# A change to a kernel

A Trainium2 kernel in raw Bass. Each change is traced through the code before it is run; then its result is given, and at the end why.

## The inputs

From the reference program:

~~~python
kernel_name = 'mk_decoder_postln_d1_seqx_r8_868f24'
~~~

The reference program's inputs, by name, type and shape:

~~~text
x: float32 [128, 64, 128]
ctx_1024: float32 [128, 64, 128]
L0_attn_q_proj: float32 [128, 128]
L0_attn_k_proj: float32 [128, 128]
L0_attn_v_proj: float32 [128, 128]
L0_attn_o_proj: float32 [128, 128]
L0_xattn_W_Q: float32 [16, 128, 8]
L0_xattn_W_K: float32 [16, 128, 8]
L0_xattn_W_V: float32 [16, 128, 8]
L0_xattn_g_w: float32 [128, 128]
L0_xattn_g_b: float32 [128]
L0_xattn_out_w: float32 [128, 128]
L0_xattn_out_b: float32 [128]
L0_ffn_expert_sel: float32 [32, 128]
L0_ffn_keys: float32 [32, 128, 64]
L0_ffn_values: float32 [32, 64, 128]
~~~

## The kernel

This version passes the check below. Parts that the changes do not touch are left out, as marked.

~~~python
import concourse.bass as bass
from concourse import mybir
from contextlib import ExitStack
def decoder_layer(nc: bass.Bass, x, ctx_in, q_proj, k_proj, v_proj, o_proj, W_Q, W_K, W_V, g_w, g_b,
                  out_w, out_b, expert_sel, keys, values, consts, out):
    f32, f32r = mybir.dt.float32, mybir.dt.float32r
    ALU = mybir.AluOpType
    ACT = mybir.ActivationFunctionType
    AX = mybir.AxisListType
    BATCH, S, D = x.shape
    H, _, HD = W_Q.shape
    E, _, F = keys.shape
    P = 128
    TOK = 512
    TILES = BATCH * S // TOK
    PAIRS = TOK // P
    SEQS = TOK // S
    QUADS = 4
    BLOCKS = E * F // P
    TOP = 4
    GATE_PARTS = (0, 2, 4, 8)
    MAX8 = 8
    SCALE = float(HD) ** -0.5
# ... lines 24 to 26 left out
    gate_rows = nc.dram_tensor("gate_rows", (E, TOK), f32, kind="Internal").ap()
    stack = ExitStack()
    with stack:
        def sb(name, shape, dtype=f32):
            return stack.enter_context(nc.sbuf_tensor(name, shape, dtype))
        def ps(name):
            return stack.enter_context(nc.psum_tensor(name, [P, 512], f32))
        def sem(name):
            return stack.enter_context(nc.semaphore(name))
        const = sb("const", [P, consts.shape[1]])
        col = [0]
        def part(n):
            col[0] += n
            return const[:, col[0] - n:col[0]]
        ident = part(P)
# ... lines 42 to 44 left out
        q_cos, q_sin, k_cos, k_sin = part(S), part(S), part(S), part(S)
# ... lines 46 to 50 left out
        wqT, wkT, wvT, woT, wgT, wouT, selT = (wT[:, n, :] for n in range(7))
        wq2, wk2, wv2 = sb("wq2", [P, P]), sb("wk2", [P, P]), sb("wv2", [P, P])
        wq2r, wk2r = sb("wq2r", [P, P]), sb("wk2r", [P, P])
# ... lines 54 to 71 left out
        x1_tok, x1T = sb("x1_tok", [P, PAIRS, D]), sb("x1T", [P, TOK])
        c_tok, cT = sb("c_tok", [P, PAIRS, D]), sb("cT", [P, TOK])
        x1b_tok = sb("x1b_tok", [P, PAIRS, D])
        k2c, k2s, q2c, q2s = sb("k2c", [P, TOK]), sb("k2s", [P, TOK]), sb("q2c", [P, TOK]), sb("q2s", [P, TOK])
# ... lines 76 to 82 left out
        x2_tok, x2T = sb("x2_tok", [P, PAIRS, D]), sb("x2T", [P, TOK])
        x2T_hi, x2T_lo = sb("x2T_hi", [P, TOK], f32r), sb("x2T_lo", [P, TOK], f32r)
        sel_e, sel_d = sb("sel_e", [P, PAIRS, E]), sb("sel_d", [P, PAIRS, E])
# ... lines 86 to 90 left out
        x2c_tok = sb("x2c_tok", [P, PAIRS, D])
        hidden = [sb(f"hidden{n}", [P, TOK]) for n in range(2)]
        yT, out_tok = sb("yT", [P, TOK]), sb("out_tok", [P, PAIRS, D])
        h_tok = [sb(f"h{n}_tok", [P, PAIRS, D]) for n in range(3)]
# ... lines 95 to 99 left out
        A = [ps("attn0"), ps("attn1")]
        R = [ps("ret0"), ps("ret1")]
        M = ps("third")
        HB = [ps("hid0"), ps("hid1")]
        Y = ps("expert_sum")
# ... lines 105 to 110 left out
        pe_xT, pe_k, pe_q, xT_set, kT_set, qT_set = (sem(n) for n in (
            "pe_xT", "pe_k", "pe_q", "xT_set", "kT_set", "qT_set"))
# ... lines 113 to 119 left out
        pe_cT, cT_set, x1b_set, pe_k2, k2_set, pe_q2, q2_set = (sem(n) for n in (
            "pe_cT", "cT_set", "x1b_set", "pe_k2", "k2_set", "pe_q2", "q2_set"))
        k2_mul, q2_mul, q2_exp_set, pe_v2, v2_set = (sem(n) for n in (
            "k2_mul", "q2_mul", "q2_exp_set", "pe_v2", "v2_set"))
# ... lines 124 to 129 left out
        pe_out, pe_x2T, x2T_set, pe_sel, sel_exp, sel_add, sel_inv = (sem(n) for n in (
            "pe_out", "pe_x2T", "x2T_set", "pe_sel", "sel_exp", "sel_add", "sel_inv"))
# ... lines 132 to 135 left out
        keys_split, x2T_split = sem("keys_split"), sem("x2T_split")
        x2c_set, pe_hid, hid_set, pe_y, yT_set, pe_ytok = (sem(n) for n in (
            "x2c_set", "pe_hid", "hid_set", "pe_y", "yT_set", "pe_ytok"))
        h_set = [sem(f"h{n}_set") for n in range(3)]
        st_set, mo_set = [sem(f"st{n}_set") for n in range(3)], [sem(f"mo{n}_set") for n in range(3)]
        ln_set, rs_set = [sem(f"ln{n}_set") for n in range(3)], [sem(f"rs{n}_set") for n in range(3)]
        x1_set, x2_set, out_set = sem("x1_set"), sem("x2_set"), sem("out_set")
        stored = sem("stored")
        block = stack.enter_context(nc.Block())
        def over_tiles(engine, turn):
            turn(0, None, None, None)
            turn(1, 0, None, None)
            turn(2, 1, 0, None)
            with engine.Fori(3, TILES) as i:
                turn(i, i - 1, i - 2, i - 3)
            turn(None, TILES - 1, TILES - 2, TILES - 3)
            turn(None, None, TILES - 1, TILES - 2)
            turn(None, None, None, TILES - 1)
        def after(engine, semaphore, value):
            if not isinstance(value, int) or value > 0:
                engine.wait_ge(semaphore, value)
        def wait_apart(engine, fixed, count, semaphore, value):
            engine.wait_ge(fixed, count)
            engine.wait_ge(semaphore, value)
        FILL = [("pair0", "scores", 0), ("pair0", "sims", 0), ("pair0", "ret", 0), ("pair0", "weighted", 2),
                ("pair1", "scores", 1), ("pair1", "sims", 1), ("pair1", "ret", 1), ("pair1", "weighted", 0),
                ("pair2", "scores", 1), ("pair2", "sims", 1), ("pair2", "ret", 1), ("pair2", "weighted", 1),
                ("pair3", "scores", 1), ("pair3", "sims", 1), ("pair3", "ret", 1), ("pair3", "weighted", 0),
                ("joint", "begin", 1), ("joint", "inverse", 1), ("joint", "project", 1), ("joint", "variance", 1)]
        assert sum(n for _, _, n in FILL) == BLOCKS
        def blocks_at(part_, step):
            at = 0
            for p_, s_, n in FILL:
                if (p_, s_) == (part_, step):
                    return range(at, at + n)
                at += n
        @block.sync
        def _(sp):
            sp.sem_inc(stored, 16)
            sp.dma_start(const[:, :], consts).then_inc(consts_in, 16)
            sp.dma_start(x_tok[:, :, :], x_tiles[0]).then_inc(x_in, 16)
            for n, w in enumerate((q_proj, k_proj, v_proj, o_proj, g_w, out_w)):
# ... lines 178 to 189 left out
            def turn(a, t, f, g, more_x=True, more_c=True):
# ... lines 191 to 193 left out
                if a is not None and more_x:
                    sp.wait_ge(pe_xT, a + 1)
                    sp.wait_ge(xr_set, a + 1)
                    sp.dma_start(x_tok[:, :, :], x_tiles[a + 1]).then_inc(x_in, 16)
                if f is not None:
                    sp.wait_ge(gatesT_set, f + 1)
                    sp.dma_start(gate_rows.rearrange("e (c p) -> c e p", c=PAIRS),
                                 gatesT[:, :]).then_inc(gates_out, 16)
                    sp.wait_ge(gates_out, 16 * f + 16)
                    rows = gate_rows.rearrange("(b two) t -> two b t", two=2)
                    for n, k in enumerate(GATE_PARTS):
                        end = (GATE_PARTS + (BLOCKS,))[n + 1]
                        for half in range(2):
                            sp.dma_start(gate_bc[F * half:F * half + F, k:end, :],
                                         rows[half:half + 1, k:end].broadcast_to([F, end - k, TOK])
                                         ).then_inc(gates_in[n], 16)
                if g is not None:
                    sp.wait_ge(out_set, 4 * g + 4)
                    sp.dma_start(out_tiles[g], out_tok[:, :, :]).then_inc(stored, 16)
            turn(0, None, None, None)
            turn(1, 0, None, None)
# ... lines 215 to 223 left out
        def _(pe):
# ... lines 225 to 229 left out
            def turned(dst, tok):
                for c in range(PAIRS):
                    last = tr(dst[:, c * P:(c + 1) * P], tok[:, c, :], ident)
                return last
            def token_values(src, w, dst):
                for c in range(PAIRS):
                    last = mm(dst[:, c * P:(c + 1) * P], src[:, c * P:(c + 1) * P], w, start=True, stop=True)
                return last
            def weighted_values(p, weights, dst):
                for b in range(2):
                    for e in range(2):
                        for q in range(QUADS):
                            last = mm(dst[32 * q:32 * q + 32, b * S:(b + 1) * S],
                                      v_pad[:, b, p * QUADS + q, 2 * e:2 * e + 2, :],
                                      weights(b, 2 * q + e), start=(e == 0), stop=(e == 1))
                return last
            def retained_values(p, dst):
                for q in range(2):
                    for head in range(4):
                        for half in range(2):
                            last = mm(dst[64 * half:64 * half + 64, q * S:(q + 1) * S],
                                      v2_pad[:, p, 2 * half + q, head * 64:head * 64 + 64],
                                      simT[half][:, (4 * q + head) * S:(4 * q + head + 1) * S],
                                      start=(head == 0), stop=(head == 3))
                return last
            def hidden_of(f, k):
                if k == 0:
                    pe.wait_ge(h_set[2], f + 1)
                    pe.wait_ge(x2T_split, 2 * f + 2)
                if k == 1:
                    pe.wait_ge(gatesT_set, f + 1)
                if k >= 2:
                    pe.wait_ge(hid_set, 16 * f + k - 1)
                hi, lo = keys_hi[:, k * P:(k + 1) * P], keys_lo[:, k * P:(k + 1) * P]
                mm(HB[k % 2][:, :], hi, x2T_hi[:, :], start=True, stop=False)
                mm(HB[k % 2][:, :], hi, x2T_lo[:, :], start=False, stop=False)
                mm(HB[k % 2][:, :], lo, x2T_hi[:, :], start=False, stop=True).then_inc(pe_hid, 1)
            def to_experts(f, k):
                if k >= 1:
                    hidden_of(f, k)
                    from_experts(f, k - 1)
            def from_experts(f, k):
                if k == 0:
                    pe.wait_ge(yT_set, f + 1)
                pe.wait_ge(hid_set, 16 * f + k + 1)
                mm(Y[:, :], vals_sb[:, k, :], hidden[k % 2][:, :],
                   start=(k == 0), stop=(k == BLOCKS - 1)).then_inc(pe_y, 1)
            def turn(a, t, f, g):
                def fill(part_, step):
                    tile = g if part_ == "joint" else f
                    if tile is not None:
                        for k in blocks_at(part_, step):
                            to_experts(tile, k)
# ... lines 283 to 289 left out
                if t is not None:
                    pe.wait_ge(attnT_set, t + 1)
                    pe.wait_ge(raw_set, 4 * t + 4)
                    for c in range(PAIRS):
                        last = mm(A[0][:, c * P:(c + 1) * P], attnT[:, c * P:(c + 1) * P], woT,
                                  start=True, stop=True)
                    last.then_inc(pe_o, 1)
                fill("joint", "project")
                if f is not None:
                    pe.wait_ge(sq_set, f + 1)
                    mm(R[1][:, :], head_mean, ret_sq[:, :], start=True, stop=True).then_inc(pe_var, 1)
                fill("joint", "variance")
                if a is not None:
                    pe.wait_ge(x_in, 16 * a + 16)
                    after(pe, h_set[0], a)
                    turned(A[0], x_tok).then_inc(pe_xT, 1)
                if g is not None:
                    from_experts(g, BLOCKS - 1)
                if t is not None:
                    pe.wait_ge(c_in, 16 * t + 16)
                    after(pe, ret_set, 4 * t)
                    turned(R[0], c_tok).then_inc(pe_cT, 1)
                if a is not None:
                    pe.wait_ge(xT_set, a + 1)
                    if f is not None:
                        pe.wait_ge(gate_set, f + 1)
                    mm(M[:, :], wqT, xT[:, :], start=True, stop=True).then_inc(pe_q, 1)
                    mm(A[0][:, :], wkT, xT[:, :], start=True, stop=True).then_inc(pe_k, 1)
                if t is not None:
                    pe.wait_ge(cT_set, t + 1)
                    mm(R[0][:, :], wk2[:, :], cT[:, :], start=True, stop=True).then_inc(pe_k2, 1)
                if f is not None:
                    pe.wait_ge(gvar_set, f + 1)
                    pe.wait_ge(gated_set, f + 1)
                    for c in range(PAIRS):
                        last = mm(R[1][:, c * P:(c + 1) * P], gated[:, c * P:(c + 1) * P], wouT,
                                  start=True, stop=True)
                    last.then_inc(pe_out, 1)
                if t is not None:
                    pe.wait_ge(x1_set, 4 * t + 4)
                    turned(A[1], x1_tok).then_inc(pe_x1T, 1)
                if g is not None:
                    pe.wait_ge(yT_set, g + 2)
                    for c in range(PAIRS):
                        last = tr(HB[0][:, c * P:(c + 1) * P], yT[:, c * P:(c + 1) * P], ident)
                    last.then_inc(pe_ytok, 1)
                if a is not None:
                    pe.wait_ge(kT_set, a + 1)
                    token_values(xT, wvT, A[0]).then_inc(pe_v, 1)
                if t is not None:
                    if f is not None:
                        pe.wait_ge(h_set[1], f + 1)
                    mm(R[1][:, :], wk2r[:, :], cT[:, :], start=True, stop=True).then_inc(pe_k2, 1)
                if t is not None:
                    pe.wait_ge(x1T_set, t + 1)
                    mm(Y[:, :], wq2r[:, :], x1T[:, :], start=True, stop=True)
                    if g is not None:
                        pe.wait_ge(h_set[2], g + 2)
                    mm(HB[0][:, :], wq2[:, :], x1T[:, :], start=True, stop=True).then_inc(pe_q2, 1)
                if f is not None:
                    pe.wait_ge(x2_set, 4 * f + 4)
                    turned(HB[1], x2_tok).then_inc(pe_x2T, 1)
                if t is not None:
                    pe.wait_ge(k2_mul, 2 * t + 1)
                    token_values(cT, wv2c[:, :], R[0]).then_inc(pe_v2, 1)
                if a is not None:
                    pe.wait_ge(v_set, 4 * a + 4)
                    pe.wait_ge(k_exp_set, 4 * a + 1)
                if f is not None:
                    pe.wait_ge(x2T_set, f + 1)
                    for c in range(PAIRS):
                        last = mm(HB[1][:, c * E:(c + 1) * E], x2T[:, c * P:(c + 1) * P], selT[:, 0:E],
                                  start=True, stop=True)
                    last.then_inc(pe_sel, 1)
                for p in range(PAIRS):
                    if a is not None:
                        if p == 0:
                            wait_apart(pe, w_rot, 4, qT_set, a + 1)
                        else:
                            wait_apart(pe, w_rot, 4, raw_set, 4 * a + p)
                        for b in range(2):
                            for half in range(2):
                                rows = slice(64 * half, 64 * half + 64)
                                last = mm(A[half][b * S:(b + 1) * S, :], qT[rows, (2 * p + b) * S:(2 * p + b + 1) * S],
                                          k_exp[rows, p % 2, :, b * S:(b + 1) * S], start=True, stop=True)
                        last.then_inc(pe_scores, 1)
                    if t is not None and p == 0:
                        if a is not None:
                            pe.wait_ge(qT_set, a + 1)
                        mm(M[:, :], wgT, x1T[:, :], start=True, stop=True).then_inc(pe_gate, 1)
                        pe.wait_ge(q2_exp_set, 4 * t + 1)
                        pe.wait_ge(v2_set, 2 * t + 2)
                        pe.wait_ge(k2_set, t + 1)
                    if f is not None and p == 0:
                        pe.wait_ge(gates_set, f + 1)
                        tr(HB[1][:, 0:P], gates[:, :, :], ident).then_inc(pe_gates, 1)
                    fill(f"pair{p}", "scores")
                    if t is not None:
                        if p > 0:
                            wait_apart(pe, w_rot, 4, ret_set, 4 * t + p)
                        for b in range(2):
                            for half in range(2):
                                rows = slice(64 * half, 64 * half + 64)
                                last = mm(R[half][b * S:(b + 1) * S, :], k2T[rows, (2 * p + b) * S:(2 * p + b + 1) * S],
                                          q2_exp[rows, p % 2, :, b * S:(b + 1) * S], start=True, stop=True)
                        last.then_inc(pe_sim, 1)
                    if f is not None and p == 0:
                        hidden_of(f, 0)
                    fill(f"pair{p}", "sims")
                    if a is not None:
                        for half in range(2):
                            pe.wait_ge(exp_set, 8 * a + 2 * p + half + 1)
                            for n in range(4):
                                last = tr(A[half][:, n * P:(n + 1) * P], probs[half][:, n * P:(n + 1) * P], ident)
                            last.then_inc(pe_probsT, 1)
                    if t is not None:
                        pe.wait_ge(decayed, 8 * t + 2 * p + 2)
                        retained_values(p, R[0]).then_inc(pe_ret, 1)
                    fill(f"pair{p}", "ret")
# ... lines 409 to 413 left out
                            pe.wait_ge(k_exp_set, 4 * a + p + 2)
                        weighted_values(p, lambda b, hp: probsT[hp // 4][
                            :, (hp % 4) * P + b * S:(hp % 4) * P + (b + 1) * S], A[0]).then_inc(pe_attn, 1)
                    fill(f"pair{p}", "weighted")
            pe.wait_ge(w_copied, 2)
            pe.wait_ge(w_rot, 4)
            pe.wait_ge(w_mean, 3)
# ... lines 421 to 425 left out
        def _(act):
# ... lines 427 to 439 left out
            def values_out():
                for h2 in range(2):
                    d = slice(HD * h2, HD * h2 + HD)
                    for b in range(2):
                        own = A[0][S * b:S * b + S, :].rearrange("p (n e d) -> p n e d", e=2, d=16)
                        run(v_pad[64 * h2:64 * h2 + 64, b, :, 0:4:3, d], own[:, :, :, d], ACT.Copy).then_inc(v_set, 1)
            def root(n, i):
                act.wait_ge(mo_set[n], 4 * i + 4)
                run(var_ln[n][:, :], moments[n][:, :, 1:2].rearrange("p c o -> p (c o)"), ACT.Ln,
                    bias=eps).then_inc(ln_set[n], 1)
                act.wait_ge(ln_set[n], i + 1)
                run(rstd[n][:, :], var_ln[n][:, :], ACT.Exp, scale=-0.5).then_inc(rs_set[n], 1)
            def turn(a, t, f, g):
# ... lines 453 to 457 left out
                if f is not None:
                    act.wait_ge(pe_var, f + 1)
                    run(grs[:, :], R[1][:, :], ACT.Ln, bias=eps).then_inc(gvar_set, 1)
                    act.wait_ge(gvar_set, f + 1)
                    run(grs[:, :], grs[:, :], ACT.Exp, scale=-0.5).then_inc(grs_set, 1)
                if a is not None:
                    act.wait_ge(pe_xT, a + 1)
                    run(xT[:, :], A[0][:, :], ACT.Copy).then_inc(xT_set, 1)
                if t is not None:
                    act.wait_ge(pe_cT, t + 1)
                    run(cT[:, :], R[0][:, :], ACT.Copy).then_inc(cT_set, 1)
                if g is not None:
                    act.wait_ge(pe_y, 16 * g + 16)
                    run(yT[:, :], Y[:, :], ACT.Copy).then_inc(yT_set, 1)
                if a is not None:
                    act.wait_ge(pe_k, a + 1)
                    run(kT[:, :], A[0][:, :], ACT.Copy).then_inc(kT_set, 1)
                    act.wait_ge(pe_q, a + 1)
                    run(qT[:, :], M[:, :], ACT.Copy).then_inc(qT_set, 1)
                if t is not None:
                    act.wait_ge(pe_x1T, t + 1)
                    run(x1T[:, :], A[1][:, :], ACT.Copy).then_inc(x1T_set, 1)
                if a is not None:
                    act.wait_ge(pe_v, a + 1)
                    values_out()
                if f is not None:
                    root(1, f)
                if f is not None:
                    act.wait_ge(pe_x2T, f + 1)
                    run(x2T[:, :], HB[1][:, :], ACT.Copy).then_inc(x2T_set, 1)
                    act.wait_ge(pe_sel, f + 1)
                    run(sel_e[:, :, :], HB[1][:, 0:PAIRS * E], ACT.Exp, scale=-1.0).then_inc(sel_exp, 1)
                if t is not None:
                    act.wait_ge(pe_v2, t + 1)
                    for b in range(2):
                        rows = slice(S * b, S * b + S)
                        own = v2_pad[rows, :, :, :].rearrange("p c n (h w) -> p (c n) h w", w=72)
                        run(own[:, :, :, 32 * b:32 * b + HD],
                            R[0][rows, :].rearrange("p (m h d) -> p m h d", h=4, d=HD), ACT.Copy).then_inc(v2_set, 1)
                if a is not None:
                    act.wait_ge(x_in, 16 * a + 16)
                    after(act, h_set[0], a)
                    run(xr_tok[:, :, :], x_tok[:, :, :], ACT.Copy).then_inc(xr_set, 1)
                if f is not None:
                    act.wait_ge(x2T_set, f + 1)
                    run(x2T_hi[:, :], x2T[:, :], ACT.Copy).then_inc(x2T_split, 1)
                if t is not None:
                    act.wait_ge(pe_gate, t + 1)
                    run(sw[:, :], M[:, :], ACT.Exp, scale=-1.0, bias=gb_neg[:, :]).then_inc(sw_exp, 1)
                if f is not None:
                    act.wait_ge(pe_gates, f + 1)
                    after(act, gates_out, 16 * f)
                    run(gatesT[:, :], HB[1][:, 0:P], ACT.Copy).then_inc(gatesT_set, 1)
                for p in range(PAIRS):
                    if a is not None:
                        for half in range(2):
                            act.wait_ge(shifted, 8 * a + 2 * p + half + 1)
                            run(probs[half][:, :], probs[half][:, :], ACT.Exp, scale=SCALE).then_inc(exp_set, 1)
                    if a is not None:
                        for half in range(2):
                            act.wait_ge(pe_probsT, 8 * a + 2 * p + half + 1)
                            run(probsT[half][:, :], A[half][:, :], ACT.Copy).then_inc(probsT_set, 1)
                    if t is not None and p == 0:
                        act.wait_ge(sw_exp, t + 1)
                        run(sw[:, :], sw[:, :], ACT.Ln, bias=one).then_inc(sw_log, 1)
                        act.wait_ge(sw_log, t + 1)
                        run(sw[:, :], sw[:, :], ACT.Exp, scale=-1.0).then_inc(sw_inv, 1)
                    if t is not None:
                        act.wait_ge(pe_ret, 4 * t + p + 1)
                        run(ret_sep[:, p * P:(p + 1) * P], R[0][:, 0:P], ACT.Copy).then_inc(ret_set, 1)
                    if a is not None:
                        act.wait_ge(pe_attn, 4 * a + p + 1)
# ... lines 530 to 534 left out
        def _(dve):
# ... lines 536 to 561 left out
            def norm_stats(n, i):
                for c in range(PAIRS):
                    v.bn_stats(stats[n][:, c, :], h_tok[n][:, c, :]).then_inc(st_set[n], 1)
                dve.wait_ge(st_set[n], 4 * i + 4)
                v.memset(spare[:, :], 0.0)
                for c in range(PAIRS):
                    v.bn_aggr(moments[n][:, c, :], stats[n][:, c, :]).then_inc(mo_set[n], 1)
            def norm_apply(n, i, dst, done):
                dve.wait_ge(mo_set[n], 4 * i + 4)
                dve.wait_ge(rs_set[n], i + 1)
                for c in range(PAIRS):
                    v.tensor_scalar(dst[:, c, :], h_tok[n][:, c, :], moments[n][:, c, 0:1], rstd[n][:, c:c + 1],
                                    ALU.subtract, ALU.mult).then_inc(done, 1)
            def gate_block(f, k):
                if k in GATE_PARTS:
                    dve.wait_ge(gates_in[GATE_PARTS.index(k)], 32 * f + 32)
                dve.wait_ge(pe_hid, 16 * f + k + 1)
                if k >= 2:
                    dve.wait_ge(pe_y, 16 * f + k - 1)
                v.scalar_tensor_tensor(out=hidden[k % 2][:, :], in0=HB[k % 2][:, :], scalar=0.0,
                                       in1=gate_bc[:, k, :], op0=ALU.max, op1=ALU.mult).then_inc(hid_set, 1)
            def over_seqs(ap):
                return ap.rearrange("p (a t) -> p a t", a=1).broadcast_to([P, SEQS, S])
            def seqs(ap):
                return ap.rearrange("p (a t) -> p a t", t=S)
            def toks(bank):
                return bank[:, :].rearrange("p (c d) -> p c d", c=PAIRS)
            def turn(a, t, f, g):
                def fill(part_, step):
                    tile = g if part_ == "joint" else f
                    if tile is not None:
                        for k in blocks_at(part_, step):
                            gate_block(tile, k)
# ... lines 595 to 613 left out
                if f is not None:
# ... lines 615 to 625 left out
                    dve.wait_ge(retT_set, 8 * f + 8)
                    v.tensor_tensor(gated[:, :], gated[:, :], gateT[:, :], ALU.mult).then_inc(gated_set, 1)
                if t is not None:
                    dve.wait_ge(pe_k2, 2 * t + 1)
                    after(dve, k2_set, t)
                    v.tensor_tensor(seqs(k2c[:, :]), seqs(R[0][:, :]), over_seqs(k_cos), ALU.mult).then_inc(k2_mul, 1)
                if f is not None:
                    dve.wait_ge(pe_out, f + 1)
                    dve.wait_ge(x1b_set, f + 1)
                    v.tensor_tensor(h_tok[1][:, :, :], toks(R[1]), x1b_tok[:, :, :], ALU.add).then_inc(h_set[1], 1)
                    dve.wait_ge(h_set[1], f + 1)
                    norm_stats(1, f)
                if g is not None:
                    dve.wait_ge(pe_ytok, g + 1)
                    dve.wait_ge(x2c_set, g + 1)
                    v.tensor_tensor(h_tok[2][:, :, :], toks(HB[0]), x2c_tok[:, :, :], ALU.add).then_inc(h_set[2], 1)
                if f is not None:
                    norm_apply(1, f, x2_tok, x2_set)
                if t is not None:
                    dve.wait_ge(pe_k2, 2 * t + 2)
                    v.tensor_tensor(seqs(k2s[:, :]), seqs(R[1][:, :]), over_seqs(k_sin), ALU.mult).then_inc(k2_mul, 1)
                    dve.wait_ge(pe_q2, t + 1)
                    v.tensor_tensor(seqs(q2c[:, :]), seqs(HB[0][:, :]), over_seqs(q_cos), ALU.mult).then_inc(q2_mul, 1)
                    v.tensor_tensor(seqs(q2s[:, :]), seqs(Y[:, :]), over_seqs(q_sin), ALU.mult).then_inc(q2_mul, 1)
                if f is not None:
                    dve.wait_ge(sel_exp, f + 1)
                    v.tensor_scalar(sel_d[:, :, :], sel_e[:, :, :], 1.0, None, ALU.add).then_inc(sel_add, 1)
                    dve.wait_ge(sel_add, f + 1)
                    v.reciprocal(sel_g[:, :, 0:E], sel_d[:, :, :]).then_inc(sel_inv, 1)
# ... lines 655 to 663 left out
                    dve.wait_ge(matched, 4 * f + 4)
                    v.tensor_tensor(gates[:, :, :], sel_g[:, :, 0:E], sel_m[:, :, 0:E],
                                    ALU.subtract).then_inc(gates_set, 1)
                for p in range(PAIRS):
                    if a is not None:
                        dve.wait_ge(pe_scores, 4 * a + p + 1)
                        for half in range(2):
                            n = 8 * a + 2 * p + half
                            after(dve, sum_set, n - 1)
                            v.tensor_tensor(seqs(probs[half][:, :]), seqs(A[half][:, :]), over_seqs(causal),
                                            ALU.add).then_inc(masked, 1)
                            dve.wait_ge(masked, n + 1)
                            v.tensor_reduce(row_max[:, half, :], seqs(probs[half][:, :]), axis=AX.X,
                                            op=ALU.max).then_inc(max_set, 1)
                    fill(f"pair{p}", "scores")
                    if t is not None:
                        dve.wait_ge(pe_sim, 4 * t + p + 1)
                        for half in range(2):
                            v.tensor_tensor(simT[half][:, :], R[half][:, :], decay[:, 8 * half * S:8 * (half + 1) * S],
                                            ALU.mult).then_inc(decayed, 1)
                    if g is not None and p == 0:
                        dve.wait_ge(h_set[2], g + 2)
                        norm_stats(2, g)
                    fill(f"pair{p}", "sims")
                    if a is not None:
                        for half in range(2):
                            dve.wait_ge(exp_set, 8 * a + 2 * p + half + 1)
                            v.tensor_reduce(row_sum[:, p, half, :], seqs(probs[half][:, :]), axis=AX.X,
                                            op=ALU.add).then_inc(sum_set, 1)
                    fill(f"pair{p}", "ret")
                    if a is not None and p == PAIRS - 1:
                        dve.wait_ge(sum_set, 8 * a + 8)
                        v.reciprocal(row_inv[:, :, :],
                                     row_sum[:, :, :, :].rearrange("p c g j -> p c (g j)")).then_inc(inv_set, 1)
                    fill(f"pair{p}", "weighted")
                    if t is not None and p == 0:
                        dve.wait_ge(sw_inv, t + 1)
                        v.scalar_tensor_tensor(out=gateT[:, :], in0=M[:, :], scalar=gb[:, :], in1=sw[:, :],
                                               op0=ALU.add, op1=ALU.mult).then_inc(gate_set, 1)
                    if g is not None and p == 0:
                        dve.wait_ge(stored, 16 * g + 16)
# ... lines 705 to 707 left out
        def _(pool):
# ... lines 709 to 713 left out
            def expand(src, p, dst, done):
                heads = src[:, p * P:(p + 1) * P].rearrange("p (a t) -> p a t", a=1).broadcast_to([P, 8, P])
                pick = head_pick.rearrange("p (a t) -> p a t", t=1).broadcast_to([P, 8, P])
                gp.tensor_tensor(dst[:, p % 2, :, :], heads, pick, ALU.mult).then_inc(done, 1)
            def turn(a, t, f, g):
# ... lines 719 to 733 left out
                for p in range(PAIRS):
                    if a is not None:
                        for half in range(2):
                            pool.wait_ge(max_set, 8 * a + 2 * p + half + 1)
                            top = row_max[:, half, :].rearrange("p (a o) -> p a o", o=1).broadcast_to([P, 8, S])
                            s = probs[half][:, :].rearrange("p (a t) -> p a t", t=S)
# ... lines 740 to 742 left out
                    if t is not None and p + 2 < PAIRS:
                        pool.wait_ge(pe_sim, 4 * t + p + 1)
                        expand(q2T, p + 2, q2_exp, q2_exp_set)
                    if a is not None and p + 2 < PAIRS:
                        expand(kT, p + 2, k_exp, k_exp_set)
                    if t is not None and p == 1:
                        pool.wait_ge(x1_set, 4 * t + 4)
                        if f is not None:
                            pool.wait_ge(x2_set, 4 * f + 4)
                        gp.tensor_tensor(x1b_tok[:, :, :], x1_tok[:, :, :],
                                         ob[:, :].rearrange("p (a d) -> p a d", a=1).broadcast_to([P, PAIRS, D]),
                                         ALU.add).then_inc(x1b_set, 1)
                    if f is not None and p == 1:
                        if t is None:
                            pool.wait_ge(x2_set, 4 * f + 4)
                        gp.tensor_copy(x2c_tok[:, :, :], x2_tok[:, :, :]).then_inc(x2c_set, 1)
                if a is not None:
                    wait_apart(pool, bias_in, 32, inv_set, a + 1)
# ... lines 761 to 764 left out
def constant_table():
    import numpy as np
    P, S, H, HD = 128, 64, 16, 8
# ... lines 768 to 776 left out
    scale = base[None, :] ** power[:, None]
# ... lines 778 to 786 left out
_INS = ["x", "ctx_1024", "L0_attn_q_proj", "L0_attn_k_proj", "L0_attn_v_proj", "L0_attn_o_proj",
        "L0_xattn_W_Q", "L0_xattn_W_K", "L0_xattn_W_V", "L0_xattn_g_w", "L0_xattn_g_b",
        "L0_xattn_out_w", "L0_xattn_out_b", "L0_ffn_expert_sel", "L0_ffn_keys", "L0_ffn_values"]
def kernel(**inputs):
# ... lines 791 to 797 left out
    for name, a in named:
        arrays[f"in_{name}"] = a
        args.append(nc.dram_tensor(f"in_{name}", a.shape, mybir.dt.from_np(a.dtype), kind="ExternalInput").ap())
    args.append(nc.dram_tensor("out_0", inputs["x"].shape, mybir.dt.float32, kind="ExternalOutput").ap())
# ... lines 802 to 805 left out
~~~

## The check

Each version is built for the chip and then run in the instruction-level simulator with its race detector on. The run must end, and the outputs must be finite and agree with the reference within bounds. A version can fail by a data race, a semaphore race, a deadlock, NaN or inf, wrong values, a read of memory that it has not written, or a refusal by the build. The simulator fills memory that was never written with NaN and refuses most reads of bytes that still belong to an earlier tile. The race detector takes semaphore waits and drains, with what follows from them, as order. Queue order serves between TensorE's matmuls and transposes, except in the row-tile case below; on another engine it does not order a compute instruction's write after an earlier compute instruction's read, whatever the distance. It also counts as data races, when nothing orders them, two engines on one PSUM bank and 32-partition quadrant, reads included; two matmuls from different row tiles of one tiling mode into one bank and quadrant; and two Pool instructions in which different Q7 cores both read or both write the same 16 partitions, the cores being counted from each operand's start partition. A wait on an engine's compute instruction covers its earlier compute instructions. Most reads of SBUF or PSUM bytes last written under another tensor's name are refused, padding included.

## Change 1, to the kernel above

~~~diff
--- before.py
+++ after.py
@@ -157,11 +157,11 @@
         def wait_apart(engine, fixed, count, semaphore, value):
             engine.wait_ge(fixed, count)
             engine.wait_ge(semaphore, value)
-        FILL = [("pair0", "scores", 0), ("pair0", "sims", 0), ("pair0", "ret", 0), ("pair0", "weighted", 2),
+        FILL = [("pair0", "scores", 0), ("pair0", "sims", 0), ("pair0", "ret", 0), ("pair0", "weighted", 1),
                 ("pair1", "scores", 1), ("pair1", "sims", 1), ("pair1", "ret", 1), ("pair1", "weighted", 0),
                 ("pair2", "scores", 1), ("pair2", "sims", 1), ("pair2", "ret", 1), ("pair2", "weighted", 1),
                 ("pair3", "scores", 1), ("pair3", "sims", 1), ("pair3", "ret", 1), ("pair3", "weighted", 0),
-                ("joint", "begin", 1), ("joint", "inverse", 1), ("joint", "project", 1), ("joint", "variance", 1)]
+                ("joint", "begin", 0), ("joint", "inverse", 1), ("joint", "project", 1), ("joint", "variance", 1), ("joint", "late", 1), ("joint", "after", 1)]
         assert sum(n for _, _, n in FILL) == BLOCKS
         def blocks_at(part_, step):
             at = 0
@@ -203,6 +203,8 @@
                     rows = gate_rows.rearrange("(b two) t -> two b t", two=2)
                     for n, k in enumerate(GATE_PARTS):
                         end = (GATE_PARTS + (BLOCKS,))[n + 1]
+                        if g is not None and n == len(GATE_PARTS) - 1:
+                            sp.wait_ge(yT_set, f + 1)
                         for half in range(2):
                             sp.dma_start(gate_bc[F * half:F * half + F, k:end, :],
                                          rows[half:half + 1, k:end].broadcast_to([F, end - k, TOK])
@@ -303,8 +305,6 @@
                     pe.wait_ge(x_in, 16 * a + 16)
                     after(pe, h_set[0], a)
                     turned(A[0], x_tok).then_inc(pe_xT, 1)
-                if g is not None:
-                    from_experts(g, BLOCKS - 1)
                 if t is not None:
                     pe.wait_ge(c_in, 16 * t + 16)
                     after(pe, ret_set, 4 * t)
@@ -328,11 +328,6 @@
                 if t is not None:
                     pe.wait_ge(x1_set, 4 * t + 4)
                     turned(A[1], x1_tok).then_inc(pe_x1T, 1)
-                if g is not None:
-                    pe.wait_ge(yT_set, g + 2)
-                    for c in range(PAIRS):
-                        last = tr(HB[0][:, c * P:(c + 1) * P], yT[:, c * P:(c + 1) * P], ident)
-                    last.then_inc(pe_ytok, 1)
                 if a is not None:
                     pe.wait_ge(kT_set, a + 1)
                     token_values(xT, wvT, A[0]).then_inc(pe_v, 1)
@@ -342,13 +337,16 @@
                     mm(R[1][:, :], wk2r[:, :], cT[:, :], start=True, stop=True).then_inc(pe_k2, 1)
                 if t is not None:
                     pe.wait_ge(x1T_set, t + 1)
-                    mm(Y[:, :], wq2r[:, :], x1T[:, :], start=True, stop=True)
-                    if g is not None:
-                        pe.wait_ge(h_set[2], g + 2)
-                    mm(HB[0][:, :], wq2[:, :], x1T[:, :], start=True, stop=True).then_inc(pe_q2, 1)
+                    if a is not None:
+                        pe.wait_ge(qT_set, a + 1)
+                    mm(M[:, :], wq2[:, :], x1T[:, :], start=True, stop=True).then_inc(pe_q2, 1)
+                fill("joint", "late")
                 if f is not None:
                     pe.wait_ge(x2_set, 4 * f + 4)
-                    turned(HB[1], x2_tok).then_inc(pe_x2T, 1)
+                    turned(A[1], x2_tok).then_inc(pe_x2T, 1)
+                if t is not None:
+                    pe.wait_ge(k2_mul, 2 * t + 2)
+                    mm(R[1][:, :], wq2r[:, :], x1T[:, :], start=True, stop=True).then_inc(pe_q2, 1)
                 if t is not None:
                     pe.wait_ge(k2_mul, 2 * t + 1)
                     token_values(cT, wv2c[:, :], R[0]).then_inc(pe_v2, 1)
@@ -358,13 +356,15 @@
                 if f is not None:
                     pe.wait_ge(x2T_set, f + 1)
                     for c in range(PAIRS):
-                        last = mm(HB[1][:, c * E:(c + 1) * E], x2T[:, c * P:(c + 1) * P], selT[:, 0:E],
+                        last = mm(A[1][:, c * E:(c + 1) * E], x2T[:, c * P:(c + 1) * P], selT[:, 0:E],
                                   start=True, stop=True)
                     last.then_inc(pe_sel, 1)
                 for p in range(PAIRS):
                     if a is not None:
                         if p == 0:
                             wait_apart(pe, w_rot, 4, qT_set, a + 1)
+                            if f is not None:
+                                pe.wait_ge(sel_exp, f + 1)
                         else:
                             wait_apart(pe, w_rot, 4, raw_set, 4 * a + p)
                         for b in range(2):
@@ -373,15 +373,19 @@
                                 last = mm(A[half][b * S:(b + 1) * S, :], qT[rows, (2 * p + b) * S:(2 * p + b + 1) * S],
                                           k_exp[rows, p % 2, :, b * S:(b + 1) * S], start=True, stop=True)
                         last.then_inc(pe_scores, 1)
+                    if g is not None and p == 0:
+                        for k in blocks_at("joint", "after"):
+                            to_experts(g, k)
                     if t is not None and p == 0:
-                        if a is not None:
-                            pe.wait_ge(qT_set, a + 1)
+                        pe.wait_ge(q2_mul, 2 * t + 2)
                         mm(M[:, :], wgT, x1T[:, :], start=True, stop=True).then_inc(pe_gate, 1)
                         pe.wait_ge(q2_exp_set, 4 * t + 1)
                         pe.wait_ge(v2_set, 2 * t + 2)
                         pe.wait_ge(k2_set, t + 1)
                     if f is not None and p == 0:
                         pe.wait_ge(gates_set, f + 1)
+                        if g is not None:
+                            pe.wait_ge(hid_set, 16 * g + 16)
                         tr(HB[1][:, 0:P], gates[:, :, :], ident).then_inc(pe_gates, 1)
                     fill(f"pair{p}", "scores")
                     if t is not None:
@@ -393,8 +397,8 @@
                                 last = mm(R[half][b * S:(b + 1) * S, :], k2T[rows, (2 * p + b) * S:(2 * p + b + 1) * S],
                                           q2_exp[rows, p % 2, :, b * S:(b + 1) * S], start=True, stop=True)
                         last.then_inc(pe_sim, 1)
-                    if f is not None and p == 0:
-                        hidden_of(f, 0)
+                    if g is not None and p == 0:
+                        from_experts(g, BLOCKS - 1)
                     fill(f"pair{p}", "sims")
                     if a is not None:
                         for half in range(2):
@@ -402,6 +406,11 @@
                             for n in range(4):
                                 last = tr(A[half][:, n * P:(n + 1) * P], probs[half][:, n * P:(n + 1) * P], ident)
                             last.then_inc(pe_probsT, 1)
+                    if g is not None and p == 0:
+                        pe.wait_ge(yT_set, g + 2)
+                        for c in range(PAIRS):
+                            last = tr(HB[0][:, c * P:(c + 1) * P], yT[:, c * P:(c + 1) * P], ident)
+                        last.then_inc(pe_ytok, 1)
                     if t is not None:
                         pe.wait_ge(decayed, 8 * t + 2 * p + 2)
                         retained_values(p, R[0]).then_inc(pe_ret, 1)
@@ -414,6 +423,8 @@
                             pe.wait_ge(k_exp_set, 4 * a + p + 2)
                         weighted_values(p, lambda b, hp: probsT[hp // 4][
                             :, (hp % 4) * P + b * S:(hp % 4) * P + (b + 1) * S], A[0]).then_inc(pe_attn, 1)
+                    if f is not None and p == 0:
+                        hidden_of(f, 0)
                     fill(f"pair{p}", "weighted")
             pe.wait_ge(w_copied, 2)
             pe.wait_ge(w_rot, 4)
@@ -466,9 +477,6 @@
                 if t is not None:
                     act.wait_ge(pe_cT, t + 1)
                     run(cT[:, :], R[0][:, :], ACT.Copy).then_inc(cT_set, 1)
-                if g is not None:
-                    act.wait_ge(pe_y, 16 * g + 16)
-                    run(yT[:, :], Y[:, :], ACT.Copy).then_inc(yT_set, 1)
                 if a is not None:
                     act.wait_ge(pe_k, a + 1)
                     run(kT[:, :], A[0][:, :], ACT.Copy).then_inc(kT_set, 1)
@@ -484,9 +492,9 @@
                     root(1, f)
                 if f is not None:
                     act.wait_ge(pe_x2T, f + 1)
-                    run(x2T[:, :], HB[1][:, :], ACT.Copy).then_inc(x2T_set, 1)
+                    run(x2T[:, :], A[1][:, :], ACT.Copy).then_inc(x2T_set, 1)
                     act.wait_ge(pe_sel, f + 1)
-                    run(sel_e[:, :, :], HB[1][:, 0:PAIRS * E], ACT.Exp, scale=-1.0).then_inc(sel_exp, 1)
+                    run(sel_e[:, :, :], A[1][:, 0:PAIRS * E], ACT.Exp, scale=-1.0).then_inc(sel_exp, 1)
                 if t is not None:
                     act.wait_ge(pe_v2, t + 1)
                     for b in range(2):
@@ -498,9 +506,6 @@
                     act.wait_ge(x_in, 16 * a + 16)
                     after(act, h_set[0], a)
                     run(xr_tok[:, :, :], x_tok[:, :, :], ACT.Copy).then_inc(xr_set, 1)
-                if f is not None:
-                    act.wait_ge(x2T_set, f + 1)
-                    run(x2T_hi[:, :], x2T[:, :], ACT.Copy).then_inc(x2T_split, 1)
                 if t is not None:
                     act.wait_ge(pe_gate, t + 1)
                     run(sw[:, :], M[:, :], ACT.Exp, scale=-1.0, bias=gb_neg[:, :]).then_inc(sw_exp, 1)
@@ -508,11 +513,19 @@
                     act.wait_ge(pe_gates, f + 1)
                     after(act, gates_out, 16 * f)
                     run(gatesT[:, :], HB[1][:, 0:P], ACT.Copy).then_inc(gatesT_set, 1)
+                if f is not None:
+                    act.wait_ge(x2T_set, f + 1)
+                    if g is not None:
+                        act.wait_ge(pe_hid, 16 * g + 16)
+                    run(x2T_hi[:, :], x2T[:, :], ACT.Copy).then_inc(x2T_split, 1)
                 for p in range(PAIRS):
                     if a is not None:
                         for half in range(2):
                             act.wait_ge(shifted, 8 * a + 2 * p + half + 1)
                             run(probs[half][:, :], probs[half][:, :], ACT.Exp, scale=SCALE).then_inc(exp_set, 1)
+                    if g is not None and p == 0:
+                        act.wait_ge(pe_y, 16 * g + 16)
+                        run(yT[:, :], Y[:, :], ACT.Copy).then_inc(yT_set, 1)
                     if a is not None:
                         for half in range(2):
                             act.wait_ge(pe_probsT, 8 * a + 2 * p + half + 1)
@@ -635,18 +648,21 @@
                     v.tensor_tensor(h_tok[1][:, :, :], toks(R[1]), x1b_tok[:, :, :], ALU.add).then_inc(h_set[1], 1)
                     dve.wait_ge(h_set[1], f + 1)
                     norm_stats(1, f)
-                if g is not None:
-                    dve.wait_ge(pe_ytok, g + 1)
-                    dve.wait_ge(x2c_set, g + 1)
-                    v.tensor_tensor(h_tok[2][:, :, :], toks(HB[0]), x2c_tok[:, :, :], ALU.add).then_inc(h_set[2], 1)
-                if f is not None:
+                if f is not None:
+                    if g is not None:
+                        dve.wait_ge(x2c_set, g + 1)
                     norm_apply(1, f, x2_tok, x2_set)
                 if t is not None:
                     dve.wait_ge(pe_k2, 2 * t + 2)
                     v.tensor_tensor(seqs(k2s[:, :]), seqs(R[1][:, :]), over_seqs(k_sin), ALU.mult).then_inc(k2_mul, 1)
-                    dve.wait_ge(pe_q2, t + 1)
-                    v.tensor_tensor(seqs(q2c[:, :]), seqs(HB[0][:, :]), over_seqs(q_cos), ALU.mult).then_inc(q2_mul, 1)
-                    v.tensor_tensor(seqs(q2s[:, :]), seqs(Y[:, :]), over_seqs(q_sin), ALU.mult).then_inc(q2_mul, 1)
+                    dve.wait_ge(pe_q2, 2 * t + 1)
+                    v.tensor_tensor(seqs(q2c[:, :]), seqs(M[:, :]), over_seqs(q_cos), ALU.mult).then_inc(q2_mul, 1)
+                if g is not None:
+                    for k in blocks_at("joint", "late"):
+                        gate_block(g, k)
+                if t is not None:
+                    dve.wait_ge(pe_q2, 2 * t + 2)
+                    v.tensor_tensor(seqs(q2s[:, :]), seqs(R[1][:, :]), over_seqs(q_sin), ALU.mult).then_inc(q2_mul, 1)
                 if f is not None:
                     dve.wait_ge(sel_exp, f + 1)
                     v.tensor_scalar(sel_d[:, :, :], sel_e[:, :, :], 1.0, None, ALU.add).then_inc(sel_add, 1)
@@ -664,6 +680,9 @@
                     dve.wait_ge(matched, 4 * f + 4)
                     v.tensor_tensor(gates[:, :, :], sel_g[:, :, 0:E], sel_m[:, :, 0:E],
                                     ALU.subtract).then_inc(gates_set, 1)
+                if g is not None:
+                    for k in blocks_at("joint", "after"):
+                        gate_block(g, k)
                 for p in range(PAIRS):
                     if a is not None:
                         dve.wait_ge(pe_scores, 4 * a + p + 1)
@@ -681,15 +700,18 @@
                         for half in range(2):
                             v.tensor_tensor(simT[half][:, :], R[half][:, :], decay[:, 8 * half * S:8 * (half + 1) * S],
                                             ALU.mult).then_inc(decayed, 1)
-                    if g is not None and p == 0:
-                        dve.wait_ge(h_set[2], g + 2)
-                        norm_stats(2, g)
                     fill(f"pair{p}", "sims")
                     if a is not None:
                         for half in range(2):
                             dve.wait_ge(exp_set, 8 * a + 2 * p + half + 1)
                             v.tensor_reduce(row_sum[:, p, half, :], seqs(probs[half][:, :]), axis=AX.X,
                                             op=ALU.add).then_inc(sum_set, 1)
+                    if g is not None and p == 0:
+                        dve.wait_ge(pe_ytok, g + 1)
+                        dve.wait_ge(x2c_set, g + 1)
+                        v.tensor_tensor(h_tok[2][:, :, :], toks(HB[0]), x2c_tok[:, :, :], ALU.add).then_inc(h_set[2], 1)
+                        dve.wait_ge(h_set[2], g + 2)
+                        norm_stats(2, g)
                     fill(f"pair{p}", "ret")
                     if a is not None and p == PAIRS - 1:
                         dve.wait_ge(sum_set, 8 * a + 8)
@@ -745,6 +767,8 @@
                         expand(q2T, p + 2, q2_exp, q2_exp_set)
                     if a is not None and p + 2 < PAIRS:
                         expand(kT, p + 2, k_exp, k_exp_set)
+                    if g is not None and p == 1:
+                        pool.wait_ge(h_set[2], g + 2)
                     if t is not None and p == 1:
                         pool.wait_ge(x1_set, 4 * t + 4)
                         if f is not None:
~~~

### Trace

1. The hunks in order.
- `FILL`: pair0 weighted 2→1, joint begin 1→0, new joint late 1 and after 1.
- SP: wait on `yT_set` before the last `gate_bc` part.
- PE: `from_experts(g, 15)` and the `yT` transposes move into p 0. q2 goes to M and R[1] instead of HB[0] and Y, with two `pe_q2` increments. x2T and selection go to A[1]. `hidden_of(f, 0)` moves behind the weighted values.
- ACT: the `yT` copy moves behind the p 0 exps, x2T and selection read A[1], and `x2T_hi` moves behind `gatesT`.
- DVE: the h2 add moves to p 0, the stats move behind it and the row sums there, q2 reads M and R[1], and there are two new gate blocks.
- Pool: wait on `h_set[2]` at p 1.

2. Block numbering: 1+3+4+3+5 = 16, which meets the assert. k=0 is in pair0, 1-3 in pair1, 4-7 in pair2, 8-10 in pair3, 11-13 in inverse, project and variance, 14 is late and 15 is after. The begin range is now empty. PE and DVE take 14 and 15 in the same sequence.

3. Does block 14 have its inputs? `hidden_of(g,14)` waits `hid_set` 16g+13, so HB[0] from block 12 is read. `from_experts(13)` waits 16g+14. DVE waits `pe_hid` 16g+15 and `pe_y` 16g+13, all issued by then. Block 15 waits `hid_set` 16g+14. `from_experts(14)` needs 16g+15, the late DVE block. DVE's block 15 needs `pe_y` 16g+14, issued in late. No circle appears here.

4. Y: the old `wq2r` write is gone, so only expert sums use Y. The last one runs in p 0 after `hid_set` 16g+16. ACT waits `pe_y` 16g+16 and copies. The next k=0 waits `yT_set` f+1 = g+2. Closed by that line.

5. M at a middle turn (a=5, t=4, f=3): the q matmul waits `gate_set` 4 and ACT copies to qT. `pe.wait_ge(qT_set, a + 1)` precedes the q2 matmul. DVE reads it into `q2c`. `pe.wait_ge(q2_mul, 2 * t + 2)` precedes the gate matmul. With a=None, is the old gate read by DVE and ACT finished? `gated_set` f+1 comes after DVE's gateT instruction, which itself waited on `sw_inv`. Both readers are covered.

6. R[1]: the out result is read before `h_set[1]` f+1, then `wk2r` writes and DVE makes k2s. `k2_mul` 2t+2 precedes the `wq2r` write. DVE reads it for q2s after `pe_q2` 2t+2. Sims follow the `q2_mul` wait. The `pe_q2` counts are 1, 2 for t=0 and 3, 4 for t=1. The DVE waits match, and both increments come from PE, whose matmuls the Trainium skill's TensorE page says complete in program order.

7. A[1]: the x1 transpose is copied and `x1T_set` is awaited before x2 enters. Selection enters after `x2T_set`. Scores wait `sel_exp` f+1. With a=None, the next A[1] writer follows PE's earlier wait on `gates_set`, which derives from `sel_exp`. The bank holds PAIRS*E = 128 selection columns. Full-array and half-row matmuls are separated by these waits.

8. HB[1]: block 15 writes it, DVE reads it, and the `gates` transpose waits `hid_set` 16g+16. ACT copies, and block 1 of f waits `gatesT_set`. With g=None, f=0, no expert block has used it yet.

9. HB[0]: block 14 is consumed before `from_experts(14)` passes. The yT transpose follows `yT_set` g+2. DVE adds from it and increments `h_set[2]`. `hidden_of(f,0)` waits `h_set[2]` f+1 = g+2, so no PE write meets that read.

10. Can the p 0 circle lock? PE issues scores and block 15; DVE finishes block 15 and the maxima. PE issues the gate matmul, gates and sims; ACT does `gatesT`, then `x2T_hi`, then the exps. `from_experts(15)` comes before the exp waits, so ACT's `pe_y` wait is satisfied. PE transposes probs after both exps, then yT. DVE's row sums, then its add, need these, and the add also needs `x2c_set` g+1 from Pool's previous turn. PE's `decayed` wait needs DVE work placed before the add. The chain runs forward.

11. `x2T_hi` is read by block 15 of g. `act.wait_ge(pe_hid, 16 * g + 16)` orders the overwrite. The writer of `x2T_lo` is left out, in lines not guessed at. It must read the new hi to form the low part, and the printed count 2f+2 shows a second increment. Would it block? If it sat before work that `gates_set` or `q2_exp_set` needs, ACT's later position could lock. No printed line shows that placement, so this remains an open risk.

12. `gate_bc`: blocks 0-7 of g are read before `gates_set` f+1, hence before SP starts. Part 8:16 is still read by block 15. SP waits `yT_set` f+1 = g+2, after all 16 products, and each product waited on its DVE block. SP issues the first three parts beforehand, so blocks 0-7 of f are not held. `gate_rows` is rewritten only after the DVE waits on all four `gates_in`.

13. `hidden` buffers: block 0 of f overwrites `hidden[0]`. Its wait on `pe_hid` 16f+1 names a PE instruction after `from_experts(g,15)`, so both old readers are done.

14. `x2c_tok` for g must survive until the moved add. Pool's `h_set[2]` g+2 wait precedes the copy of f. `x2_tok` is overwritten by `norm_apply(1, f)`, and the added `x2c_set` g+1 wait replaces the one removed with the add. Pool's h wait is at p 1 while the add is at p 0, so it is reachable.

15. `h_tok[2]` is rewritten after `norm_apply(2, g-1)`. The Trainium skill gives ACT and DVE strict FIFO queues, but the check does not take that for a write after a read. The wait on `pe_ytok` closes it, since PE had waited `hid_set` 16g+16, behind the older apply. The stats and moments follow the same wait.

16. Ends of the pipeline. Turn 2 has f=0, g=None: `h_set[2]` ≥ 1 and `yT_set` ≥ 1 rely on initial increments that the g+2 counts already imply. The last turn has g only: blocks 11-15, the final product, ACT copy, transposes, add and stats all keep their p 0 positions. The ACT `root(2, g)` site is left out. Its result is still used after p 0 stats.

17. Weighing: no printed line gives a fault. The riskiest new access is the overwrite of `gate_bc[:, 8:16]` beside block 15, closed by `sp.wait_ge(yT_set, f + 1)`. The remaining doubt is a deadlock through the unseen `x2T_lo` writer. The forecast is a pass.

Verdict before the run: it passes the check (chance of passing: 80 in 100).

### Result

The version passed the check.

## Why change 1 passed

A near version failed with a data race:

~~~text
RaceCondition: Single-core race (core 0)
WRITE(x2_tok) without proper synchronization with prior op READ(x2_tok) which is Pool instruction #357, but this WRITE is only synchronized with Pool instructions through #356.
Prior Instruction I-3721 :  PL TensorCopy out=[dt.float32@x2c_tok_set:[[512, 128], [1, 512]]] in=[dt.float32@x2_tok_set:[[512, 128], [1, 512]]]  update:S[x2c_set]++1
[cut]
~~~

From that version to this one:

~~~diff
--- before.py
+++ after.py
@@ -650,4 +650,6 @@
                     norm_stats(1, f)
                 if f is not None:
+                    if g is not None:
+                        dve.wait_ge(x2c_set, g + 1)
                     norm_apply(1, f, x2_tok, x2_set)
                 if t is not None:
@@ -766,4 +768,6 @@
                     if a is not None and p + 2 < PAIRS:
                         expand(kT, p + 2, k_exp, k_exp_set)
+                    if g is not None and p == 1:
+                        pool.wait_ge(h_set[2], g + 2)
                     if t is not None and p == 1:
                         pool.wait_ge(x1_set, 4 * t + 4)
~~~

The easiest place to break was the move of the `h_tok[2]` add out of its old place before `norm_apply(1, f, x2_tok, x2_set)`. The wait on `x2c_set` g + 1 stood with that add. It held back the overwrite of `x2_tok` until Pool's `gp.tensor_copy(x2c_tok[:, :, :], x2_tok[:, :, :])` of the previous turn had read it.

The near version lacks that wait before the apply, and its message names this pair: a WRITE of `x2_tok` against Pool #357, I-3721, a TensorCopy into `x2c_tok`. "Only synchronized with Pool instructions through #356" fits `dve.wait_ge(x1b_set, f + 1)`: the x1b add stands just before the copy on Pool. So #356 is likely that add, met as `a` runs out. The rule, that a wait covers only up to its own instruction, comes from the check and the message. Here `dve.wait_ge(x2c_set, g + 1)` covers the copy itself.

The second hunk keeps Pool's next copy from overwriting `x2c_tok` before the moved add reads it. `x2_set` 4f + 4 no longer implies that add. In the turn with only `f` and `g`, the printed lines show no other order. A version lacking this wait alone: not run.

On a chip. No chip run of this version is shown, and a pass in the simulator leaves that open.

The trace in hindsight. The forecast was right. Step 14 decided it: it found both `x2c_tok` and `x2_tok`, and closed them with `h_set[2]` g+2 and `x2c_set` g+1. It did not follow the draining turns, where these waits matter most, and step 17 ranked `gate_bc` as riskiest instead. One sentence of step 16 is wrong in its wording: of blocks 11 to 15 only block 15 has its hidden matmuls on PE at p 0, while those of blocks 11 to 14 run before the pair loop. The pass settles step 11's open doubt in the simulator: the unseen `x2T_lo` writer causes no deadlock there. Step 15 rested on the left-out place of `norm_apply(2, g-1)`, and step 16 on the left-out site of `root(2, g)`.

To carry over. When an instruction moves later on its queue, list which later writes relied on its waits and which other engines relied on its coming before a signalled instruction, and check both in the draining turns, where fewer other waits cover them.
